# Rescheduling of the first layer's candidate matmuls, with three candidate chunks evacuated to SBUF and the pool and vector tail order rearranged

A Trainium2 kernel in raw Bass, reviewed for correctness before it was run.

## The reference

~~~python
import numpy as np
import jax
import jax.numpy as jnp
def _softmax(x, axis=-1):
    return jax.nn.softmax(x, axis=axis)
def _gelu(x):
    return jax.nn.gelu(x, approximate=True)
def _silu(x):
    return jax.nn.silu(x)
def _sigmoid(x):
    return jax.nn.sigmoid(x)
def _layernorm(x, axis=-1, eps=1e-05):
    m = jnp.mean(x, axis=axis, keepdims=True)
    v = jnp.var(x, axis=axis, keepdims=True)
    return (x - m) / jnp.sqrt(v + eps)
def _scatter_add(tgt, idx, src, axis=0):
    return tgt.at[idx].add(src)
def _segment_sum(src, seg, n):
    return jax.ops.segment_sum(src, seg, n)
kernel_name = 'mk_cond_resid_d2_seqx_r4_c0d4d3'
def setup_inputs(seed: int=0):
    np.random.seed(seed)
    _w = jnp.asarray
    def _rec_inputs():
        import jax
        import jax.numpy as jnp
        _rk = jax.random.key(seed)
        x = -0.0003929 + 0.9999 * jax.random.normal(jax.random.fold_in(_rk, 1), (64, 64, 256), jnp.float32)
        _lenS = 64 - jax.random.randint(jax.random.fold_in(_rk, 7), (64,), 0, max(1, 64 // 4) + 1, jnp.int32)
        _lenS2 = 64 - jax.random.randint(jax.random.fold_in(_rk, 8), (64,), 0, max(1, 64 // 4) + 1, jnp.int32)
        cond_1024 = 0.00782532 + 1.00527 * jax.random.normal(jax.random.fold_in(_rk, 11), (64, 256), jnp.float32)
        return (x, cond_1024)
    x, cond_1024 = _rec_inputs()
    def _L0_cond_setup():
        import jax, jax.numpy as jnp
        import numpy as np
        EPS = 1e-08
        key = jax.random.key(seed)
        ks = jax.random.split(key, 8)
        B, S, D, H = (8, 512, 256, 256)
        scale = 1.0 / np.sqrt(D)
        return {'input_seq': jax.random.normal(ks[0], (B, S, D), dtype=jnp.float32), 'initial_hidden': jax.random.normal(ks[1], (B, H), dtype=jnp.float32), 'W_f': jax.random.normal(ks[2], (H, D), dtype=jnp.float32) * scale, 'b_f': jnp.zeros((H,), dtype=jnp.float32), 'W_i': jax.random.normal(ks[3], (H, D), dtype=jnp.float32) * scale, 'b_i': jnp.zeros((H,), dtype=jnp.float32), 'W_h': jax.random.normal(ks[4], (H, D), dtype=jnp.float32) * scale, 'b_h': jnp.zeros((H,), dtype=jnp.float32)}
    _L0_cond_all = _L0_cond_setup()
    _L0_cond_in = {k: v for k, v in _L0_cond_all.items() if k in ('W_f', 'b_f', 'W_i', 'b_i', 'W_h', 'b_h')}
    del _L0_cond_all
    def _L1_cond_setup():
        import jax, jax.numpy as jnp
        import numpy as np
        N, T, D, H = (128, 128, 256, 256)
        key = jax.random.key(seed)
        k1, k2, k3, k4 = jax.random.split(key, 4)
        x = jax.random.normal(k1, (N, T, D), dtype=jnp.float32)
        h0 = jax.random.normal(k2, (N, H), dtype=jnp.float32)
        Wx = jax.random.normal(k3, (D, H), dtype=jnp.float32) / np.sqrt(D)
        Wh = jax.random.normal(k4, (H, H), dtype=jnp.float32) / np.sqrt(H)
        b = jnp.zeros((H,), dtype=jnp.float32)
        return {'x': x, 'h0': h0, 'Wx': Wx, 'Wh': Wh, 'b': b}
    _L1_cond_all = _L1_cond_setup()
    _L1_cond_in = {k: v for k, v in _L1_cond_all.items() if k in ('Wx', 'Wh', 'b')}
    del _L1_cond_all
    return {'x': x, 'cond_1024': cond_1024, 'L0_cond_W_f': _L0_cond_in['W_f'], 'L0_cond_b_f': _L0_cond_in['b_f'], 'L0_cond_W_i': _L0_cond_in['W_i'], 'L0_cond_b_i': _L0_cond_in['b_i'], 'L0_cond_W_h': _L0_cond_in['W_h'], 'L0_cond_b_h': _L0_cond_in['b_h'], 'L1_cond_Wx': _L1_cond_in['Wx'], 'L1_cond_Wh': _L1_cond_in['Wh'], 'L1_cond_b': _L1_cond_in['b']}
def reference(x, cond_1024, L0_cond_W_f, L0_cond_b_f, L0_cond_W_i, L0_cond_b_i, L0_cond_W_h, L0_cond_b_h, L1_cond_Wx, L1_cond_Wh, L1_cond_b):
    import jax
    import jax.numpy as jnp
    def _L0_cond_ref(input_seq, initial_hidden, W_f, b_f, W_i, b_i, W_h, b_h):
        import jax, jax.numpy as jnp
        import numpy as np
        EPS = 1e-08
        forget_gate = jax.nn.sigmoid(jnp.einsum('bsd,hd->bsh', input_seq, W_f) + b_f)
        input_gate = jax.nn.sigmoid(jnp.einsum('bsd,hd->bsh', input_seq, W_i) + b_i)
        gate_sum = forget_gate + input_gate + EPS
        forget_norm = forget_gate / gate_sum
        input_norm = input_gate / gate_sum
        candidate = jnp.einsum('bsd,hd->bsh', input_seq, W_h) + b_h
        new_info = input_norm * candidate
        log_ret = jnp.log(forget_norm + EPS)
        log_cumprod = jnp.cumsum(log_ret, axis=1)
        B, _, H = log_cumprod.shape
        padded = jnp.concatenate([jnp.zeros((B, 1, H), dtype=log_cumprod.dtype), log_cumprod], axis=1)
        scaling = jnp.exp(log_cumprod[:, -1:, :] - padded[:, :-1, :])
        hidden = jnp.cumsum(scaling * new_info, axis=1)
        hidden = hidden + jnp.exp(log_cumprod) * initial_hidden[:, None, :]
        return hidden
    def _L1_cond_ref(x, h0, Wx, Wh, b):
        import jax, jax.numpy as jnp
        import numpy as np
        N, T, D, H = (128, 128, 256, 256)
        xp = jnp.einsum('ntd,dh->nth', x, Wx) + b
        def step(prev_h, xp_t):
            next_h = jnp.tanh(xp_t + prev_h @ Wh)
            return (next_h, next_h)
        _, h = jax.lax.scan(step, h0, jnp.swapaxes(xp, 0, 1))
        return jnp.swapaxes(h, 0, 1)
    x = x + _L0_cond_ref(x, cond_1024, L0_cond_W_f, L0_cond_b_f, L0_cond_W_i, L0_cond_b_i, L0_cond_W_h, L0_cond_b_h)
    x = x + _L1_cond_ref(x, cond_1024, L1_cond_Wx, L1_cond_Wh, L1_cond_b)
    return x
_drawn_inputs = setup_inputs
def setup_inputs(seed=0):
    import zlib
    import numpy as np
    out = dict(_drawn_inputs(seed))
    spreads = {'L0_cond_b_f': (0.0, 0.8),
     'L0_cond_b_i': (0.0, 0.8),
     'L0_cond_b_h': (0.0, 0.8),
     'L1_cond_b': (0.0, 0.1)}
    factors = {}
    for name, (base, spread) in spreads.items():
        noise = np.random.default_rng([zlib.crc32(name.encode()), seed]).standard_normal(out[name].shape)
        drawn = base * np.exp(spread * noise) if base else spread * noise
        out[name] = jnp.asarray(drawn.astype(out[name].dtype))
    for name, factor in factors.items():
        out[name] = (out[name] * factor).astype(out[name].dtype)
    return out
~~~

## The kernel before

This version passed the check below.

~~~python
from contextlib import ExitStack
import concourse.bass as bass
from concourse import mybir
F32 = mybir.dt.float32
F32R = mybir.dt.float32r
BF16 = mybir.dt.bfloat16
ALU = mybir.AluOpType
ACT = mybir.ActivationFunctionType
P = 128
B = 64
S = 64
D = 256
HALVES = D // P
T = 8
NCH = S // T
COLS = T * B
CH = HALVES * COLS
RING = 4
EPS = 1e-8
def build(nc, x, cond, w_f, b_f, w_i, b_i, w_h, b_h, wx, wh, b_x, out):
    with ExitStack() as ctx:
        def sb(name, shape, dt=F32):
            return ctx.enter_context(nc.sbuf_tensor(name, shape, dt))
        def sem(name):
            return ctx.enter_context(nc.semaphore(name))
        x_rows = sb("x_rows", [P, 2, T // 2 * D])
        o_rows = x_rows
        d_first = x_rows[:, 0, :].rearrange("p (a c) -> p a c", a=2)
        x_hi = sb("x_hi", [P, NCH, HALVES, COLS], F32R)
        x_lo = sb("x_lo", [P, NCH, HALVES, COLS], F32R)
        r_d = sb("r_d", [P, NCH + 1, HALVES, COLS])
        q_s = sb("q_s", [P, NCH, HALVES, COLS])
        den = sb("den", [P, RING, HALVES, COLS])
        suf = sb("suf", [P, 2, HALVES, COLS])
        h_t = sb("h_t", [P, 2, HALVES, COLS])
        w_rows = h_t[:, :, :, :].rearrange("p n a c -> p (n a c)")[:, 0:3 * HALVES * D]\
            .rearrange("p (g a d) -> p g a d", g=3, a=HALVES)
        wt_hi = sb("wt_hi", [P, 3, HALVES, D], F32R)
        wt_lo = sb("wt_lo", [P, 3, HALVES, D], F32R)
        wx_f = sb("wx_f", [P, HALVES, D])
        wx_hi = sb("wx_hi", [P, HALVES, D], F32R)
        wx_lo = sb("wx_lo", [P, HALVES, D], F32R)
        wh_f = sb("wh_f", [P, HALVES, D])
        cond_rows = sb("cond_rows", [B, D])
        bias = sb("bias", [P, 3, HALVES])
        bx_rows = sb("bx_rows", [3, D])
        bx_rest = sb("bx_rest", [3, D])
        bx_part = sb("bx_part", [3, D], BF16)
        bx_part2 = sb("bx_part2", [3, D], BF16)
        bx_3 = sb("bx_3", [3, D], BF16)
        ones = sb("ones", [3, COLS], BF16)
        ident = sb("ident", [P, P])
        first = sb("first", [P, 1])
        ps = ctx.enter_context(nc.psum_tensor("ps", [P, 8, COLS], F32))
        XT, CAND = 4, 6
        x_landed = [sem(f"x_landed{q}") for q in range(2)]
        w_landed = [sem(f"w_landed{g}") for g in range(3)]
        cond_landed = sem("cond_landed")
        wx_landed = sem("wx_landed")
        wh_landed = sem("wh_landed")
        bias_landed = sem("bias_landed")
        bx_landed = sem("bx_landed")
        zeroed = sem("zeroed")
        ident_ready = sem("ident_ready")
        wt_in_psum = sem("wt_in_psum")
        wt_hi_ready = sem("wt_hi_ready")
        wt_lo_ready = sem("wt_lo_ready")
        h0_ready = sem("h0_ready")
        bx_step = sem("bx_step")
        bx_ready = sem("bx_ready")
        xt_in_psum = sem("xt_in_psum")
        x_hi_ready = sem("x_hi_ready")
        x_lo_ready = sem("x_lo_ready")
        gate_in_psum = sem("gate_in_psum")
        gate_ready = sem("gate_ready")
        den_ready = sem("den_ready")
        ln_ready = sem("ln_ready")
        inv_ready = sem("inv_ready")
        u_ready = sem("u_ready")
        r_ready = sem("r_ready")
        ones_ready = sem("ones_ready")
        suf_steps = sem("suf_steps")
        i_inv_ready = sem("i_inv_ready")
        q_ready = sem("q_ready")
        q_last_ready = sem("q_last_ready")
        cand_in_psum = sem("cand_in_psum")
        w_ready = [sem(f"w_ready{a}") for a in range(HALVES)]
        s_steps = sem("s_steps")
        d_steps = sem("d_steps")
        x_sum_ready = sem("x_sum_ready")
        xd_ready = sem("xd_ready")
        x1_ready = sem("x1_ready")
        x1_hi_ready = sem("x1_hi_ready")
        x1_lo_ready = sem("x1_lo_ready")
        z_in_psum = sem("z_in_psum")
        h_ready = sem("h_ready")
        o_ready = sem("o_ready")
        o_in_psum = sem("o_in_psum")
        o_rows_ready = sem("o_rows_ready")
        o_stored = [sem(f"o_stored{q}") for q in range(2)]
        def chunk_rows(tensor, c):
            return tensor[:, c * T:(c + 1) * T, :].rearrange("b (j k) d -> j b (k d)", j=2)
        def cols(t, n=1):
            return slice(t * B, (t + n) * B)
        def half_cols(th):
            return cols(th * T // 2, T // 2)
        def chunk_of(n):
            return NCH - 1 - n
        CAND_ORDER = [7, 6, 5, 4, 0, 3, 2, 1]
        CAND_BANK = [CAND, CAND, CAND, XT, 0, 2, CAND, XT]
        EARLY_AFTER = {4: 0, 6: 1}
        EARLY = len(EARLY_AFTER)
        W_BEFORE = [0, 1, 2, 3, 4, 6, 7, 8, 9]
        block = ctx.enter_context(nc.Block())
        @block.sync
        def _(sp):
            def load_x(n):
                for j in range(2):
                    sp.dma_start(x_rows[j * B:(j + 1) * B, n % 2, :], chunk_rows(x, chunk_of(n))[j])\
                        .then_inc(x_landed[n % 2], 16)
            load_x(0)
            for g, w in enumerate((w_f, w_i)):
                sp.dma_start(w_rows[:, g, :, :], w.rearrange("(a p) d -> p a d", p=P)).then_inc(w_landed[g], 16)
            load_x(1)
            sp.dma_start(w_rows[:, 2, :, :], w_h.rearrange("(a p) d -> p a d", p=P)).then_inc(w_landed[2], 16)
            sp.dma_start(cond_rows[:, :], cond).then_inc(cond_landed, 16)
            sp.dma_start(wx_f[:, :, :], wx.rearrange("(a p) d -> p a d", p=P)).then_inc(wx_landed, 16)
            sp.dma_start(wh_f[:, :, :], wh.rearrange("(a p) d -> p a d", p=P)).then_inc(wh_landed, 16)
            for n in range(2, NCH):
                sp.wait_ge(xt_in_psum, n - 1)
                load_x(n)
            for c in range(NCH):
                sp.wait_ge(o_rows_ready, 2 * c + 2)
                for j in range(2):
                    sp.dma_start(chunk_rows(out, c)[j], o_rows[j * B:(j + 1) * B, c % 2, :])\
                        .then_inc(o_stored[c % 2], 16)
            for q in range(2):
                sp.wait_ge(o_stored[q], 32 * (NCH // 2))
        @block.gpsimd
        def _(pool):
            nc.gpsimd.memset(ident[:, :], 0.0).then_inc(zeroed, 1)
            pool.wait_ge(zeroed, 1)
            nc.gpsimd.affine_select(out=ident[:, :], in_=ident[:, :], compare_op=ALU.not_equal, fill=1.0,
                                    base=0, pattern=[[-1, P]], channel_multiplier=1).then_inc(ident_ready, 1)
            def i_by_den(n):
                pool.wait_ge(inv_ready, n + 1)
                nc.gpsimd.tensor_tensor(q_s[:, chunk_of(n)], q_s[:, chunk_of(n)], den[:, n % RING], ALU.mult)\
                    .then_inc(i_inv_ready, 1)
            def q_chunk(n):
                pool.wait_ge(i_inv_ready, n + 1)
                pool.wait_ge(suf_steps, T * (n + 1))
                nc.gpsimd.tensor_tensor(q_s[:, chunk_of(n)], q_s[:, chunk_of(n)], suf[:, n % 2], ALU.mult)\
                    .then_inc(q_ready, 1)
            def x_sum(c):
                pool.wait_ge(x_lo_ready, NCH)
                if c >= RING:
                    pool.wait_ge(o_ready, 2 * (c - RING) + 2)
                else:
                    pool.wait_ge(u_ready, NCH - RING + c + 1)
                nc.gpsimd.tensor_tensor(den[:, c % RING], x_hi[:, c].bitcast(F32), x_lo[:, c].bitcast(F32),
                                        ALU.add).then_inc(x_sum_ready, 1)
            def d_of(c):
                return d_first if c == 0 else r_d[:, c + 1]
            def d_half(c, th):
                for t in range(th * T // 2, (th + 1) * T // 2):
                    if c or t:
                        pool.wait_ge(d_steps, T * c + t)
                    before = d_of(c)[:, :, cols(t - 1)] if t else d_of(c - 1)[:, :, cols(T - 1)]
                    nc.gpsimd.tensor_tensor(d_of(c)[:, :, cols(t)], d_of(c)[:, :, cols(t)], before, ALU.mult)\
                        .then_inc(d_steps, 1)
                pool.wait_ge(x_sum_ready, c + 1)
                pool.wait_ge(d_steps, T * c + (th + 1) * T // 2)
                nc.gpsimd.tensor_tensor(den[:, c % RING, :, half_cols(th)], den[:, c % RING, :, half_cols(th)],
                                        d_of(c)[:, :, half_cols(th)], ALU.add).then_inc(xd_ready, 1)
            def plus_eps(n):
                c = chunk_of(n)
                pool.wait_ge(u_ready, n + 1)
                if c:
                    pool.wait_ge(suf_steps, T * (n + 1))
                nc.gpsimd.tensor_scalar(d_of(c), r_d[:, c + 1], 1.0, EPS, ALU.mult, ALU.add).then_inc(r_ready, 1)
            i_by_den(0)
            for n in range(NCH - 2):
                if n + 1 < NCH - 2:
                    i_by_den(n + 1)
                q_chunk(n)
                plus_eps(n)
            x_sum(0)
            x_sum(1)
            i_by_den(NCH - 2)
            pool.wait_ge(xt_in_psum, NCH)
            i_by_den(NCH - 1)
            plus_eps_last = (NCH - 1, NCH - 2)
            plus_eps(plus_eps_last[0])
            pool.wait_ge(r_ready, NCH - 1)
            pool.wait_ge(h0_ready, 2)
            for c in range(NCH):
                if c == 1:
                    plus_eps(plus_eps_last[1])
                    pool.wait_ge(r_ready, NCH)
                if c >= 2:
                    x_sum(c)
                d_half(c, 0)
                d_half(c, 1)
        @block.scalar
        def _(act):
            act.wait_ge(ones_ready, 1)
            nc.scalar.activation(first[:, :], first[:, :], ACT.Sigmoid)
            with nc.allow_non_contiguous_dma(reason="three bias vectors of 1 KB"):
                for g, b in enumerate((b_f, b_i, b_h)):
                    act.dma_start(bias[:, g, :], b.rearrange("(a p) -> p a", p=P)).then_inc(bias_landed, 16)
            for j in range(3):
                act.dma_start(bx_rows[j:j + 1, :], b_x.rearrange("(a n) -> a n", a=1)).then_inc(bx_landed, 16)
            def split_x(n):
                act.wait_ge(xt_in_psum, n + 1)
                nc.scalar.activation(x_hi[:, chunk_of(n)], ps[:, XT:XT + 2], ACT.Copy).then_inc(x_hi_ready, 1)
            def split_w(g):
                act.wait_ge(wt_in_psum, g + 1)
                nc.scalar.activation(wt_hi[:, g], ps[:, g].rearrange("p (a h) -> p a h", a=HALVES), ACT.Copy)\
                    .then_inc(wt_hi_ready, 1)
            def sigmoids(n):
                c = chunk_of(n)
                for g in range(2):
                    for a in range(HALVES):
                        act.wait_ge(gate_in_psum, 4 * n + 2 * g + a + 1)
                        to = (r_d[:, c + 1, a], q_s[:, c, a])[g]
                        nc.scalar.activation(to, ps[:, 2 * g + a], ACT.Sigmoid, bias=bias[:, g, a:a + 1])\
                            .then_inc(gate_ready, 1)
            def inverses(n):
                for k in range(n, n + 2):
                    act.wait_ge(den_ready, k + 1)
                    nc.scalar.activation(den[:, k % RING], den[:, k % RING], ACT.Ln).then_inc(ln_ready, 1)
                    if k == n and n + 3 < NCH:
                        split_x(n + 3)
                for k in range(n, n + 2):
                    act.wait_ge(ln_ready, k + 1)
                    nc.scalar.activation(den[:, k % RING], den[:, k % RING], ACT.Exp, scale=-1.0)\
                        .then_inc(inv_ready, 1)
            split_w(0)
            split_x(0)
            split_w(1)
            split_w(2)
            act.wait_ge(wt_in_psum, 4)
            for a in range(HALVES):
                nc.scalar.activation(r_d[:, 0, a, cols(T - 1)], ps[:, 3, cols(a)], ACT.Copy).then_inc(h0_ready, 1)
            act.wait_ge(wx_landed, 16)
            nc.scalar.activation(wx_hi[:, :, :], wx_f[:, :, :], ACT.Copy).then_inc(wt_hi_ready, 1)
            act.wait_ge(bias_landed, 48)
            split_x(1)
            for n in range(0, NCH, 2):
                sigmoids(n)
                if n + 2 < NCH:
                    split_x(n + 2)
                sigmoids(n + 1)
                inverses(n)
            def tanh(c, t):
                if c >= 2 and t == 0:
                    act.wait_ge(o_ready, 2 * (c - 1))
                for a in range(HALVES):
                    act.wait_ge(z_in_psum, HALVES * (T * c + t) + a + 1)
                    nc.scalar.activation(h_t[:, c % 2, a, cols(t)],
                                         ps[:, 4 * (c % 2) + 2 * a + t % 2, cols(t // 2)], ACT.Tanh)\
                        .then_inc(h_ready, 1)
            def split_x1(c, th):
                act.wait_ge(x1_ready, 2 * c + th + 1)
                nc.scalar.activation(x_hi[:, c, :, half_cols(th)], den[:, c % RING, :, half_cols(th)], ACT.Copy)\
                    .then_inc(x1_hi_ready, 1)
            def out_rows(c, part):
                act.wait_ge(o_in_psum, T // 2 * c + 2 * part + 2)
                if c >= 2 and part == 0:
                    act.wait_ge(o_stored[c % 2], 32 * (c // 2))
                banks = slice(4 * (c % 2) + 2 * part, 4 * (c % 2) + 2 * part + 2)
                to = o_rows[:, c % 2, 2 * part * D:2 * (part + 1) * D].rearrange("p (k d) -> p k d", k=2)
                nc.scalar.activation(to, ps[:, banks, D:2 * D], ACT.Copy).then_inc(o_rows_ready, 1)
            split_x1(0, 0)
            split_x1(0, 1)
            for c in range(NCH):
                for t in range(T):
                    tanh(c, t)
                    if c + 1 < NCH and t in ((0, 1) if c else (2, 3)):
                        split_x1(c + 1, t % 2)
                    if c and t in (2, 3):
                        out_rows(c - 1, t - 2)
            out_rows(NCH - 1, 0)
            out_rows(NCH - 1, 1)
        @block.vector
        def _(dve):
            def chunk_split(n):
                dve.wait_ge(x_hi_ready, n + 1)
                c = chunk_of(n)
                nc.vector.tensor_tensor(x_lo[:, c], ps[:, XT:XT + 2], x_hi[:, c].bitcast(F32), ALU.subtract)\
                    .then_inc(x_lo_ready, 1)
            def weight_split(g):
                dve.wait_ge(wt_hi_ready, g + 1)
                nc.vector.tensor_tensor(wt_lo[:, g], ps[:, g].rearrange("p (a h) -> p a h", a=HALVES),
                                        wt_hi[:, g].bitcast(F32), ALU.subtract).then_inc(wt_lo_ready, 1)
            def denominator(n):
                c = chunk_of(n)
                dve.wait_ge(gate_ready, 4 * n + 4)
                if n >= RING:
                    dve.wait_ge(i_inv_ready, n - RING + 1)
                nc.vector.scalar_tensor_tensor(den[:, n % RING], r_d[:, c + 1], EPS, q_s[:, c], ALU.add, ALU.add)\
                    .then_inc(den_ready, 1)
            def ratio(n):
                c = chunk_of(n)
                dve.wait_ge(inv_ready, n + 1)
                nc.vector.tensor_tensor(r_d[:, c + 1], r_d[:, c + 1], den[:, n % RING], ALU.mult).then_inc(u_ready, 1)
                dve.wait_ge(u_ready, n + 1)
            def suffix(n, t):
                c = chunk_of(n)
                k = T - 1 - t
                if n >= 2 and k == 0:
                    dve.wait_ge(q_ready, n - 1)
                if n or k:
                    dve.wait_ge(suf_steps, T * n + k)
                after = suf[:, n % 2, :, cols(t + 1)] if t < T - 1 else suf[:, (n + 1) % 2, :, cols(0)]
                nc.vector.scalar_tensor_tensor(suf[:, n % 2, :, cols(t)], r_d[:, c + 1, :, cols(t)], EPS, after,
                                               ALU.add, ALU.mult).then_inc(suf_steps, 1)
            def weighted(m, a):
                dve.wait_ge(cand_in_psum, 2 * m + a + 1)
                c = CAND_ORDER[m]
                if c >= 2:
                    dve.wait_ge(q_ready, NCH - c)
                else:
                    dve.wait_ge(q_last_ready, 3)
                nc.vector.scalar_tensor_tensor(q_s[:, c, a], ps[:, CAND_BANK[m] + a], bias[:, 2, a:a + 1], q_s[:, c, a],
                                               ALU.add, ALU.mult).then_inc(w_ready[a], 1)
            def weighted_first(th):
                dve.wait_ge(q_last_ready, 1 + 2 * th)
                for a in range(HALVES):
                    dve.wait_ge(cand_in_psum, 2 * CAND_ORDER.index(0) + a + 1)
                    nc.vector.scalar_tensor_tensor(q_s[:, 0, a, half_cols(th)],
                                                   ps[:, CAND_BANK[CAND_ORDER.index(0)] + a, half_cols(th)],
                                                   bias[:, 2, a:a + 1], q_s[:, 0, a, half_cols(th)],
                                                   ALU.add, ALU.mult).then_inc(w_ready[a], 1)
            def q_last(c, th=None):
                at = half_cols(th) if th is not None else slice(0, COLS)
                dve.wait_ge(i_inv_ready, NCH - c)
                dve.wait_ge(suf_steps, T * NCH)
                nc.vector.tensor_tensor(q_s[:, c, :, at], q_s[:, c, :, at], suf[:, chunk_of(c) % 2, :, at], ALU.mult)\
                    .then_inc(q_last_ready, 1)
            def prefix(c, t):
                if c == 0 and t == 0:
                    return
                if c or t > 1:
                    dve.wait_ge(s_steps, T * c + t - 1)
                before = q_s[:, c, :, cols(t - 1)] if t else q_s[:, c - 1, :, cols(T - 1)]
                now = q_s[:, c, :, cols(t)]
                nc.vector.tensor_tensor(now, now, before, ALU.add).then_inc(s_steps, 1)
            def first_layer(c, th):
                dve.wait_ge(s_steps, T * c + (th + 1) * T // 2 - 1)
                dve.wait_ge(xd_ready, 2 * c + th + 1)
                nc.vector.tensor_tensor(den[:, c % RING, :, half_cols(th)], den[:, c % RING, :, half_cols(th)],
                                        q_s[:, c, :, half_cols(th)], ALU.add).then_inc(x1_ready, 1)
            def x1_rest(c, th):
                dve.wait_ge(x1_hi_ready, 2 * c + th + 1)
                nc.vector.tensor_tensor(x_lo[:, c, :, half_cols(th)], den[:, c % RING, :, half_cols(th)],
                                        x_hi[:, c, :, half_cols(th)].bitcast(F32), ALU.subtract)\
                    .then_inc(x1_lo_ready, 1)
            def out_sum(c, th):
                dve.wait_ge(h_ready, HALVES * (T * c + (th + 1) * T // 2))
                if c >= 2 and th == 0:
                    dve.wait_ge(o_in_psum, T // 2 * (c - 1))
                to = suf[:, c % 2].rearrange("p a (k j b) -> p j a k b", j=2, k=T // 2)[:, th]
                x1 = den[:, c % RING, :, half_cols(th)].rearrange("p a (k b) -> p a k b", b=B)
                h = h_t[:, c % 2, :, half_cols(th)].rearrange("p a (k b) -> p a k b", b=B)
                nc.vector.tensor_tensor(to, x1, h, ALU.add).then_inc(o_ready, 1)
            nc.vector.memset(first[:, :], 0.0).then_inc(ones_ready, 1)
            nc.vector.memset(ones[:, :], 1.0).then_inc(ones_ready, 1)
            nc.vector.memset(suf[:, 1, :, cols(0)], 1.0).then_inc(ones_ready, 1)
            weight_split(0)
            chunk_split(0)
            weight_split(1)
            weight_split(2)
            dve.wait_ge(wt_hi_ready, 4)
            nc.vector.tensor_tensor(wx_lo[:, :, :], wx_f[:, :, :], wx_hi[:, :, :].bitcast(F32), ALU.subtract)\
                .then_inc(wt_lo_ready, 1)
            steps = [0]
            def bx(ins):
                steps[0] += 1
                ins.then_inc(bx_step, 1)
                dve.wait_ge(bx_step, steps[0])
            dve.wait_ge(bx_landed, 48)
            dve.wait_ge(ident_ready, 1)
            bx(nc.vector.tensor_copy(bx_part[:, :], bx_rows[:, :]))
            bx(nc.vector.tensor_scalar(bx_3[:, :], bx_part[:, :], ident[0:3, 0:1], None, ALU.mult))
            rest = bx_rows
            for j in (1, 2):
                bx(nc.vector.tensor_tensor(bx_rest[:, :], rest[:, :], bx_part[:, :], ALU.subtract))
                bx(nc.vector.tensor_copy(bx_part[:, :], bx_rest[:, :]))
                bx(nc.vector.tensor_scalar(bx_part2[:, :], bx_part[:, :], ident[0:3, j:j + 1], None, ALU.mult))
                bx(nc.vector.tensor_tensor(bx_3[:, :], bx_3[:, :], bx_part2[:, :], ALU.add))
                rest = bx_rest
            nc.vector.tensor_copy(bx_part[:, :], bx_3[:, :]).then_inc(bx_ready, 1)
            dve.wait_ge(ones_ready, 3)
            def product(m):
                for a in range(HALVES):
                    weighted(m, a)
            def suffixes(n):
                for t in range(T - 1, -1, -1):
                    suffix(n, t)
            chunk_split(1)
            for n in range(0, NCH, 2):
                if n:
                    ratio(n - 2)
                denominator(n)
                if n:
                    suffixes(n - 2)
                if n + 2 < NCH:
                    chunk_split(n + 2)
                if n >= 4:
                    product(n // 2 - 2)
                denominator(n + 1)
                if n + 3 < NCH:
                    chunk_split(n + 3)
                if n:
                    ratio(n - 1)
                    suffixes(n - 1)
            product(2)
            product(3)
            ratio(NCH - 2)
            suffixes(NCH - 2)
            ratio(NCH - 1)
            suffixes(NCH - 1)
            for th in range(2):
                q_last(0, th)
                weighted_first(th)
                for t in range(th * T // 2, (th + 1) * T // 2):
                    if th == 0 and t == 1:
                        for a in range(HALVES):
                            dve.wait_ge(w_ready[a], W_BEFORE[4] + 1)
                    if th == 1 and t == T // 2:
                        for a in range(HALVES):
                            dve.wait_ge(w_ready[a], W_BEFORE[4] + 3)
                    prefix(0, t)
                first_layer(0, th)
                if th == 0:
                    q_last(1)
                x1_rest(0, th)
                product(5 + th)
            product(7)
            for a in range(HALVES):
                dve.wait_ge(w_ready[a], W_BEFORE[8])
            for t in range(T):
                prefix(1, t)
            for th in range(2):
                first_layer(1, th)
            for c in range(NCH):
                if c:
                    out_sum(c - 1, 1)
                if c + 1 < NCH:
                    for th in range(2):
                        x1_rest(c + 1, th)
                if c + 2 < NCH:
                    for t in range(T):
                        prefix(c + 2, t)
                    for th in range(2):
                        first_layer(c + 2, th)
                out_sum(c, 0)
            out_sum(NCH - 1, 1)
        @block.tensor
        def _(pe):
            def transpose_w(g):
                pe.wait_ge(w_landed[g], 16)
                for dk in range(HALVES):
                    for a in range(HALVES):
                        last = nc.tensor.transpose(ps[:, g, dk * D + a * P:dk * D + (a + 1) * P],
                                                   w_rows[:, g, a, dk * P:(dk + 1) * P], ident[:, :])
                last.then_inc(wt_in_psum, 1)
            def transpose_x(n):
                pe.wait_ge(x_landed[n % 2], 32 * (n // 2 + 1))
                if n:
                    pe.wait_ge(x_lo_ready, n)
                for k in range(T // 2):
                    for dk in range(HALVES):
                        to = ps[:, XT + dk].rearrange("p (j k b) -> p k j b", j=2, k=T // 2)[:, k]
                        last = nc.tensor.transpose(to, x_rows[:, n % 2, k * D + dk * P:k * D + (dk + 1) * P],
                                                   ident[:, :])
                last.then_inc(xt_in_psum, 1)
            def split_products(to, w_hi, w_lo, c, dk, a, at, start=False, stop=False):
                rows = slice(a * P, (a + 1) * P)
                for n, (w, v) in enumerate(((w_lo, x_hi), (w_hi, x_lo), (w_hi, x_hi))):
                    last = nc.tensor.matmul(to, w[:, dk, rows], at(v[:, c, dk]), start=start and n == 0,
                                            stop=stop and n == 2, skip_group_check=True)
                return last
            def all_cols(v):
                return v
            def gates(n):
                pe.wait_ge(x_hi_ready, n + 1)
                pe.wait_ge(x_lo_ready, n + 1)
                for g in range(2):
                    if n == 0:
                        pe.wait_ge(wt_lo_ready, g + 1)
                    for a in range(HALVES):
                        if n:
                            pe.wait_ge(gate_ready, 4 * (n - 1) + 2 * g + a + 1)
                        for dk in range(HALVES):
                            last = split_products(ps[:, 2 * g + a], wt_hi[:, g], wt_lo[:, g], chunk_of(n), dk, a,
                                                  all_cols, dk == 0, dk == 1)
                        last.then_inc(gate_in_psum, 1)
            def candidate(m):
                if m > EARLY:
                    pe.wait_ge(gate_ready, 4 * NCH)
                before = max((k for k in range(m) if CAND_BANK[k] == CAND_BANK[m]), default=None)
                for a in range(HALVES):
                    if before is not None:
                        pe.wait_ge(w_ready[a], W_BEFORE[before + 1])
                    for dk in range(HALVES):
                        last = split_products(ps[:, CAND_BANK[m] + a], wt_hi[:, 2], wt_lo[:, 2], CAND_ORDER[m], dk, a,
                                              all_cols, dk == 0, dk == 1)
                    last.then_inc(cand_in_psum, 1)
            pe.wait_ge(ident_ready, 1)
            transpose_w(0)
            transpose_x(0)
            transpose_w(1)
            transpose_w(2)
            pe.wait_ge(cond_landed, 16)
            for a in range(HALVES):
                last = nc.tensor.transpose(ps[:, 3, cols(a)], cond_rows[:, a * P:(a + 1) * P], ident[0:B, 0:B])
            last.then_inc(wt_in_psum, 1)
            pe.wait_ge(wt_lo_ready, 3)
            pe.wait_ge(h0_ready, 2)
            for n in range(NCH):
                if n + 1 < NCH:
                    transpose_x(n + 1)
                gates(n)
                if n in EARLY_AFTER:
                    candidate(EARLY_AFTER[n])
            for m in range(EARLY, NCH):
                candidate(m)
            def project(c, bank, part, steps=slice(0, T // 2), first=True):
                a, par = bank // 2, bank % 2
                n = (steps.stop - steps.start) * B
                to = ps[:, 4 * (c % 2) + bank, steps.start * B:steps.stop * B]
                if part == 0:
                    nc.tensor.matmul(to, bx_part[:, a * P:(a + 1) * P], ones[:, 0:n], start=first, stop=False,
                                     skip_group_check=True)
                def at(v):
                    return v.rearrange("p (s r b) -> p r s b", r=2, b=B)[:, par, steps]
                split_products(to, wx_hi, wx_lo, c, part, a, at)
            def step_part(c, t, dk, a):
                if c or t:
                    before = h_t[:, (c - (t == 0)) % 2, dk, cols((t - 1) % T)]
                else:
                    before = r_d[:, 0, dk, cols(T - 1)]
                return nc.tensor.matmul(ps[:, 4 * (c % 2) + 2 * a + t % 2, cols(t // 2)],
                                        wh_f[:, dk, a * P:(a + 1) * P], before, start=False, stop=dk == 1,
                                        skip_group_check=True)
            def transpose_out(c, k):
                if k == 0:
                    pe.wait_ge(o_ready, 2 * c + 2)
                for a in range(HALVES):
                    last = nc.tensor.transpose(ps[:, 4 * (c % 2) + k, D + a * P:D + (a + 1) * P],
                                               suf[:, c % 2, a, k * P:(k + 1) * P], ident[:, :])
                last.then_inc(o_in_psum, 1)
            def between(c, slot):
                if c and slot in (3, 4, 5, 6):
                    transpose_out(c - 1, slot - 3)
                if c + 1 == NCH:
                    return
                if c == 0 and slot in (1, 3, 5, 7):
                    pe.wait_ge(x1_lo_ready, 2)
                    for part in range(2):
                        project(0, (1, 0, 3, 2)[slot // 2], part, slice(T // 4, T // 2), False)
                if c == 0:
                    parts = ((slot - 9,) if slot < 15 else (6, 7)) if slot >= 9 else ()
                else:
                    parts = (slot - 7,) if 7 <= slot < 15 else ()
                for p in parts:
                    if p == 0:
                        pe.wait_ge(x1_lo_ready, 2 * (c + 1) + 2)
                    if p == 0 and c == 0:
                        for a in range(HALVES):
                            pe.wait_ge(w_ready[a], W_BEFORE[8])
                    if c and p in (0, 4):
                        pe.wait_ge(o_rows_ready, 2 * (c - 1) + 1 + p // 4)
                    project(c + 1, p // 2, p % 2)
            for a in range(HALVES):
                pe.wait_ge(w_ready[a], W_BEFORE[6])
            pe.wait_ge(wt_lo_ready, 4)
            pe.wait_ge(bx_ready, 1)
            pe.wait_ge(wh_landed, 16)
            pe.wait_ge(x1_lo_ready, 1)
            for bank in range(4):
                for part in range(2):
                    project(0, bank, part, slice(0, T // 4), True)
            for c in range(NCH):
                for t in range(T):
                    if c or t:
                        pe.wait_ge(h_ready, HALVES * (T * c + t) - 1)
                    step_part(c, t, 0, 0)
                    between(c, 2 * t)
                    if c or t:
                        pe.wait_ge(h_ready, HALVES * (T * c + t))
                    step_part(c, t, 1, 0).then_inc(z_in_psum, 1)
                    step_part(c, t, 0, 1)
                    step_part(c, t, 1, 1).then_inc(z_in_psum, 1)
                    between(c, 2 * t + 1)
            for k in range(T // 2):
                transpose_out(NCH - 1, k)
_INS = ['x', 'cond_1024', 'L0_cond_W_f', 'L0_cond_b_f', 'L0_cond_W_i', 'L0_cond_b_i', 'L0_cond_W_h', 'L0_cond_b_h',
        'L1_cond_Wx', 'L1_cond_Wh', 'L1_cond_b']
def kernel(**inputs):
    import numpy as np
    import concourse.bacc as bacc
    from concourse.bass_utils import run_bass_kernel_spmd
    nc = bacc.Bacc("TRN2", target_bir_lowering=False, num_devices=1)
    arrays, args = {}, []
    for name in _INS:
        a = np.ascontiguousarray(inputs[name])
        arrays[f"in_{name}"] = a
        args.append(nc.dram_tensor(f"in_{name}", a.shape, mybir.dt.from_np(a.dtype), kind="ExternalInput").ap())
    out = nc.dram_tensor("out_x", (B, S, D), F32, kind="ExternalOutput").ap()
    build(nc, *args, out)
    result = run_bass_kernel_spmd(nc, [arrays], core_ids=[0])
    return result.results[0]["out_x"]
~~~

## The change

The change aims to start the recurrent second layer sooner by taking work off the path that leads to chunk 0. Candidate matmuls are issued earlier (after gates 2, 4 and 6) and chunk 0's candidate moves up in the order. The candidates of chunks 4, 3 and 2 are copied out of PSUM with their bias by ScalarE into idle SBUF (`x_rows`, `h_t`, `den`), so that banks 0 to 3 are free before VectorE forms those products. GpSimd runs chunk 0's and chunk 1's decay products before it finishes chunk 2, and new semaphores replace the `W_BEFORE` bookkeeping.

~~~diff
--- before.py
+++ after.py
@@ -84,8 +84,12 @@
         q_ready = sem("q_ready")
         q_last_ready = sem("q_last_ready")
         cand_in_psum = sem("cand_in_psum")
         w_ready = [sem(f"w_ready{a}") for a in range(HALVES)]
+        w_first_ready = sem("w_first_ready")
+        w_second_ready = sem("w_second_ready")
+        cand_moved = sem("cand_moved")
+        w_moved_ready = sem("w_moved_ready")
         s_steps = sem("s_steps")
         d_steps = sem("d_steps")
         x_sum_ready = sem("x_sum_ready")
         xd_ready = sem("xd_ready")
@@ -105,13 +109,14 @@
         def half_cols(th):
             return cols(th * T // 2, T // 2)
         def chunk_of(n):
             return NCH - 1 - n
-        CAND_ORDER = [7, 6, 5, 4, 0, 3, 2, 1]
-        CAND_BANK = [CAND, CAND, CAND, XT, 0, 2, CAND, XT]
-        EARLY_AFTER = {4: 0, 6: 1}
+        CAND_ORDER = [7, 6, 5, 0, 4, 3, 1, 2]
+        CAND_BANK = [CAND, CAND, CAND, XT, 0, 2, CAND, 0]
+        EARLY_AFTER = {2: 0, 4: 1, 6: 2}
         EARLY = len(EARLY_AFTER)
-        W_BEFORE = [0, 1, 2, 3, 4, 6, 7, 8, 9]
+        MOVED = {4: x_rows[:, 1, :].rearrange("p (a c) -> p a c", a=2), 3: h_t[:, 1], 2: den[:, RING - 1]}
+        MOVED_ORDER = list(MOVED)
         block = ctx.enter_context(nc.Block())
         @block.sync
         def _(sp):
             def load_x(n):
@@ -156,8 +161,10 @@
                 if c >= RING:
                     pool.wait_ge(o_ready, 2 * (c - RING) + 2)
                 else:
                     pool.wait_ge(u_ready, NCH - RING + c + 1)
+                if c == RING - 1:
+                    pool.wait_ge(w_moved_ready, MOVED_ORDER.index(2) + 1)
                 nc.gpsimd.tensor_tensor(den[:, c % RING], x_hi[:, c].bitcast(F32), x_lo[:, c].bitcast(F32),
                                         ALU.add).then_inc(x_sum_ready, 1)
             def d_of(c):
                 return d_first if c == 0 else r_d[:, c + 1]
@@ -178,28 +185,31 @@
                 if c:
                     pool.wait_ge(suf_steps, T * (n + 1))
                 nc.gpsimd.tensor_scalar(d_of(c), r_d[:, c + 1], 1.0, EPS, ALU.mult, ALU.add).then_inc(r_ready, 1)
             i_by_den(0)
-            for n in range(NCH - 2):
-                if n + 1 < NCH - 2:
-                    i_by_den(n + 1)
+            for n in range(NCH - 3):
+                i_by_den(n + 1)
                 q_chunk(n)
                 plus_eps(n)
             x_sum(0)
             x_sum(1)
-            i_by_den(NCH - 2)
             pool.wait_ge(xt_in_psum, NCH)
             i_by_den(NCH - 1)
-            plus_eps_last = (NCH - 1, NCH - 2)
-            plus_eps(plus_eps_last[0])
+            plus_eps(NCH - 1)
+            pool.wait_ge(r_ready, NCH - 2)
+            pool.wait_ge(h0_ready, 2)
+            d_half(0, 0)
+            i_by_den(NCH - 2)
+            d_half(0, 1)
+            plus_eps(NCH - 2)
             pool.wait_ge(r_ready, NCH - 1)
-            pool.wait_ge(h0_ready, 2)
-            for c in range(NCH):
-                if c == 1:
-                    plus_eps(plus_eps_last[1])
-                    pool.wait_ge(r_ready, NCH)
-                if c >= 2:
-                    x_sum(c)
+            d_half(1, 0)
+            d_half(1, 1)
+            q_chunk(NCH - 3)
+            plus_eps(NCH - 3)
+            pool.wait_ge(r_ready, NCH)
+            for c in range(2, NCH):
+                x_sum(c)
                 d_half(c, 0)
                 d_half(c, 1)
         @block.scalar
         def _(act):
@@ -254,8 +264,10 @@
                 inverses(n)
             def tanh(c, t):
                 if c >= 2 and t == 0:
                     act.wait_ge(o_ready, 2 * (c - 1))
+                if c == 1 and t == 0:
+                    act.wait_ge(w_moved_ready, MOVED_ORDER.index(3) + 1)
                 for a in range(HALVES):
                     act.wait_ge(z_in_psum, HALVES * (T * c + t) + a + 1)
                     nc.scalar.activation(h_t[:, c % 2, a, cols(t)],
                                          ps[:, 4 * (c % 2) + 2 * a + t % 2, cols(t // 2)], ACT.Tanh)\
@@ -265,13 +277,27 @@
                 nc.scalar.activation(x_hi[:, c, :, half_cols(th)], den[:, c % RING, :, half_cols(th)], ACT.Copy)\
                     .then_inc(x1_hi_ready, 1)
             def out_rows(c, part):
                 act.wait_ge(o_in_psum, T // 2 * c + 2 * part + 2)
+                if c == 1 and part == 0:
+                    act.wait_ge(w_moved_ready, MOVED_ORDER.index(4) + 1)
                 if c >= 2 and part == 0:
                     act.wait_ge(o_stored[c % 2], 32 * (c // 2))
                 banks = slice(4 * (c % 2) + 2 * part, 4 * (c % 2) + 2 * part + 2)
                 to = o_rows[:, c % 2, 2 * part * D:2 * (part + 1) * D].rearrange("p (k d) -> p k d", k=2)
                 nc.scalar.activation(to, ps[:, banks, D:2 * D], ACT.Copy).then_inc(o_rows_ready, 1)
+            def move_candidate(c):
+                for a in range(HALVES):
+                    m = CAND_ORDER.index(c)
+                    act.wait_ge(cand_in_psum, 2 * m + a + 1)
+                    nc.scalar.activation(MOVED[c][:, a], ps[:, CAND_BANK[m] + a], ACT.Identity,
+                                         bias=bias[:, 2, a:a + 1]).then_inc(cand_moved, 1)
+            act.wait_ge(xt_in_psum, NCH)
+            move_candidate(4)
+            move_candidate(3)
+            act.wait_ge(i_inv_ready, NCH - 1)
+            act.wait_ge(u_ready, NCH)
+            move_candidate(2)
             split_x1(0, 0)
             split_x1(0, 1)
             for c in range(NCH):
                 for t in range(T):
@@ -321,21 +347,22 @@
                 if c >= 2:
                     dve.wait_ge(q_ready, NCH - c)
                 else:
                     dve.wait_ge(q_last_ready, 3)
+                ready = w_ready[a] if c >= 2 else w_second_ready
                 nc.vector.scalar_tensor_tensor(q_s[:, c, a], ps[:, CAND_BANK[m] + a], bias[:, 2, a:a + 1], q_s[:, c, a],
-                                               ALU.add, ALU.mult).then_inc(w_ready[a], 1)
+                                               ALU.add, ALU.mult).then_inc(ready, 1)
             def weighted_first(th):
-                dve.wait_ge(q_last_ready, 1 + 2 * th)
+                dve.wait_ge(q_last_ready, 1 + th)
                 for a in range(HALVES):
                     dve.wait_ge(cand_in_psum, 2 * CAND_ORDER.index(0) + a + 1)
                     nc.vector.scalar_tensor_tensor(q_s[:, 0, a, half_cols(th)],
                                                    ps[:, CAND_BANK[CAND_ORDER.index(0)] + a, half_cols(th)],
                                                    bias[:, 2, a:a + 1], q_s[:, 0, a, half_cols(th)],
-                                                   ALU.add, ALU.mult).then_inc(w_ready[a], 1)
+                                                   ALU.add, ALU.mult).then_inc(w_first_ready, 1)
             def q_last(c, th=None):
                 at = half_cols(th) if th is not None else slice(0, COLS)
-                dve.wait_ge(i_inv_ready, NCH - c)
+                dve.wait_ge(i_inv_ready, NCH - 1 + c)
                 dve.wait_ge(suf_steps, T * NCH)
                 nc.vector.tensor_tensor(q_s[:, c, :, at], q_s[:, c, :, at], suf[:, chunk_of(c) % 2, :, at], ALU.mult)\
                     .then_inc(q_last_ready, 1)
             def prefix(c, t):
@@ -415,40 +442,39 @@
                 if n:
                     ratio(n - 1)
                     suffixes(n - 1)
             product(2)
-            product(3)
             ratio(NCH - 2)
+            ratio(NCH - 1)
             suffixes(NCH - 2)
-            ratio(NCH - 1)
             suffixes(NCH - 1)
             for th in range(2):
                 q_last(0, th)
                 weighted_first(th)
                 for t in range(th * T // 2, (th + 1) * T // 2):
-                    if th == 0 and t == 1:
-                        for a in range(HALVES):
-                            dve.wait_ge(w_ready[a], W_BEFORE[4] + 1)
-                    if th == 1 and t == T // 2:
-                        for a in range(HALVES):
-                            dve.wait_ge(w_ready[a], W_BEFORE[4] + 3)
+                    if t == 1 or t == T // 2:
+                        dve.wait_ge(w_first_ready, 2 * th + 2)
                     prefix(0, t)
                 first_layer(0, th)
-                if th == 0:
-                    q_last(1)
                 x1_rest(0, th)
-                product(5 + th)
-            product(7)
-            for a in range(HALVES):
-                dve.wait_ge(w_ready[a], W_BEFORE[8])
+            q_last(1)
+            product(CAND_ORDER.index(1))
+            dve.wait_ge(w_second_ready, 2)
             for t in range(T):
                 prefix(1, t)
             for th in range(2):
                 first_layer(1, th)
+            for th in range(2):
+                x1_rest(1, th)
+            for n, c in enumerate(MOVED_ORDER):
+                dve.wait_ge(cand_moved, 2 * n + 2)
+                dve.wait_ge(q_ready, NCH - c)
+                nc.vector.tensor_tensor(q_s[:, c], q_s[:, c], MOVED[c], ALU.mult).then_inc(w_moved_ready, 1)
+            dve.wait_ge(w_moved_ready, 3)
             for c in range(NCH):
                 if c:
                     out_sum(c - 1, 1)
-                if c + 1 < NCH:
+                if c and c + 1 < NCH:
                     for th in range(2):
                         x1_rest(c + 1, th)
                 if c + 2 < NCH:
                     for t in range(T):
@@ -502,9 +528,12 @@
                     pe.wait_ge(gate_ready, 4 * NCH)
                 before = max((k for k in range(m) if CAND_BANK[k] == CAND_BANK[m]), default=None)
                 for a in range(HALVES):
                     if before is not None:
-                        pe.wait_ge(w_ready[a], W_BEFORE[before + 1])
+                        if CAND_ORDER[before] in MOVED:
+                            pe.wait_ge(cand_moved, 2 * MOVED_ORDER.index(CAND_ORDER[before]) + a + 1)
+                        else:
+                            pe.wait_ge(w_ready[a], before + 1)
                     for dk in range(HALVES):
                         last = split_products(ps[:, CAND_BANK[m] + a], wt_hi[:, 2], wt_lo[:, 2], CAND_ORDER[m], dk, a,
                                               all_cols, dk == 0, dk == 1)
                     last.then_inc(cand_in_psum, 1)
@@ -568,15 +597,14 @@
                 for p in parts:
                     if p == 0:
                         pe.wait_ge(x1_lo_ready, 2 * (c + 1) + 2)
                     if p == 0 and c == 0:
-                        for a in range(HALVES):
-                            pe.wait_ge(w_ready[a], W_BEFORE[8])
+                        pe.wait_ge(w_first_ready, 4)
+                        pe.wait_ge(w_second_ready, 2)
                     if c and p in (0, 4):
                         pe.wait_ge(o_rows_ready, 2 * (c - 1) + 1 + p // 4)
                     project(c + 1, p // 2, p % 2)
-            for a in range(HALVES):
-                pe.wait_ge(w_ready[a], W_BEFORE[6])
+            pe.wait_ge(cand_moved, 2 * len(MOVED))
             pe.wait_ge(wt_lo_ready, 4)
             pe.wait_ge(bx_ready, 1)
             pe.wait_ge(wh_landed, 16)
             pe.wait_ge(x1_lo_ready, 1)
~~~

## The check

The check is the build for the chip, then a run in the instruction-level simulator with its race detector on. The run must end, and the outputs must be finite and agree with the reference within bounds. The ways it can end:

A. it passes
B. a data race: two accesses to the same memory (SBUF, PSUM or DRAM) that nothing orders, a PSUM bank conflict among them
C. a semaphore race: a wait that different increments can meet, or an increment or clear that is not ordered with a wait and can change what the wait sees
D. deadlock or hang: instructions wait on each other for ever, whether the build finds the cycle, the simulator stops, or the run times out
E. NaN or inf turns up in an output or on the way
F. wrong values: finite, but they differ from the reference by more than the check allows
G. a read of memory that was never written or still holds another tile's data, or an access out of bounds
H. the build refuses the kernel: no space, an operand or instruction that the hardware rules do not allow, or a check of the builder such as low-precision accumulation
I. the chip stops the program with an error

## The review, before the run

**Early candidates against the vector loop (highest risk).** `EARLY_AFTER = {2: 0, 4: 1, 6: 2}` moves candidate(1) from after gates(6) to after gates(4). Candidates 0, 1 and 2 all use bank `CAND`. For m=1, `before` is 0 and chunk 7 is not in `MOVED`, so PE executes `pe.wait_ge(w_ready[a], before + 1)`, that is `w_ready[0] >= 1`. Only `weighted(0, 0)` inside `product(0)` on VectorE gives that increment.

The vector loop is unchanged. At n=4 it runs `ratio(2)`, `denominator(4)`, `suffixes(2)`, `chunk_split(6)`, and only then `product(n // 2 - 2)` = `product(0)`.
- `chunk_split(6)` waits for `x_hi_ready >= 7`, the increment of `split_x(6)`.
- ScalarE reaches `split_x(6)` after `sigmoids(4)` and waits there for `xt_in_psum >= 7`. That increment belongs to `transpose_x(6)`.
- PE issues `transpose_x(6)` at the head of iteration n=5, behind candidate(1) of iteration n=4.

The cycle is PE candidate(1) → VectorE `product(0)` → VectorE `chunk_split(6)` → ScalarE `split_x(6)` → PE `transpose_x(6)` → PE candidate(1). The counts stop at `w_ready[0]=0`, `x_hi_ready=6`, `xt_in_psum=6`. No other instruction raises any of the three, and each engine's waits stand in its own program order.

In the old schedule the candidate after gates(4) was m=0, which has no wait. The old candidate(1) came after gates(6), when `transpose_x(6)` and `transpose_x(7)` had already been issued. Candidate(2) after gates(6) would be fine now for the same reason. Only the slot after gates(4) closes the loop.

**Other suspicions.**
- Bank reuse: candidate(3) in banks 4/5 skips the `gate_ready` wait because 3 is not greater than `EARLY`. gates(7) has already waited for `x_hi_ready` and `x_lo_ready` at 8, so those banks are free. Candidate(7) reuses banks 0/1 after `cand_moved` 1 and 2. Layer two's first projections wait for `cand_moved >= 6`, and chunk 1's wait for `w_first_ready >= 4` and `w_second_ready >= 2`.
- `x_rows[:, 1]`: written after `xt_in_psum >= 8`; `out_rows(1, 0)` waits for `w_moved_ready >= 1`.
- `h_t[:, 1]`: its `w_rows` alias was consumed before `wt_in_psum` 3; `tanh(1, 0)` waits for `w_moved_ready >= 2`.
- `den[:, 3]`: last readers are `i_by_den(7)` (seventh `i_inv_ready`) and `ratio(7)` (`u_ready` 8). Both are awaited, and `x_sum(3)` waits for `w_moved_ready >= 3`.
- `i_inv_ready` now counts n=0..5, 7, 6. `NCH - 1 + c` gives 7 for chunk 0 and 8 for chunk 1, which matches.
- `r_ready`: five from the loop, then 6, 7 and 8 at `plus_eps(7)`, `(6)` and `(5)`; the waits match.
- Late `q_chunk(5)`: `suffix(7, 7)` waits for `q_ready >= 6`. GpSimd's work before it needs at most `suf_steps >= 56` and `u_ready >= 8`, both earlier on VectorE. This is slow but has no cycle.
- `x1_rest(1, ·)` before the moved products needs only tanh steps 0 to 3 of chunk 0, which do not depend on them.
- Products of chunks 7, 6 and 5: the dropped `w_ready` wait before the prefixes is covered through `cand_in_psum >= 14`, which PE raises after seeing `w_ready` 3 for both halves.
- Numerics: `Identity` with the bias pointer followed by a multiply equals the former add-then-multiply. Shapes are `[P, 2, 512]` throughout.

The place that deserves the least trust is candidate(1) after gates(4) against `product(0)` behind `chunk_split(6)`. Nothing before it looks racy, so the hang comes first.

A 2%, B 2%, C 1%, D 92%, E 0.5%, F 1%, G 0.5%, H 1%, I 0%.

Forecast: D

## The result

The version deadlocked.

~~~text
DeadlockException: Deadlock detected!
simulate(): machine quiescent with 43 timeline(s) still parked — deadlock:
  core 0 I-140: parked on SemWait { wait: SyncWait { sync_type: semaphore, id: 125, ant_name: Some("inv_ready"), wait_mode: sem_ge_imm, wait_value: Some(5), wait_reg: None }, receive_overhead_ns: 35 }
  core 0 I-142: parked on DeviceAcquire { device: Engine { engine: Pool, component: WAIT_STAGE }, role: OTHER, parts: DeviceParts { mask: 65535, mode: 0 } }
  core 0 I-1630: parked on DeviceAcquire { device: Engine { engine: PE, component: WAIT_STAGE }, role: OTHER, parts: DeviceParts { mask: 65535, mode: 0 } }
  core 0 I-1630: parked on SemWait { wait: SyncWait { sync_type: semaphore, id: 134, ant_name: Some("w_ready0"), wait_mode: sem_ge_imm, wait_value: Some(1), wait_reg: None }, receive_overhead_ns: 29 }
  core 0 I-1631: parked on DeviceAcquire { device: Engine { engine: PE, component: WAIT_STAGE }, role: OTHER, parts: DeviceParts { mask: 65535, mode: 0 } }
  core 0 I-1632: parked on DeviceAcquire { device: Engine { engine: PE, component: WAIT_STAGE }, role: OTHER, parts: DeviceParts { mask: 65535, mode: 0 } }
  core 0 I-1633: parked on DeviceAcquire { device: Engine { engine: PE, component: WAIT_STAGE }, role: OTHER, parts: DeviceParts { mask: 65535, mode: 0 } }
  core 0 I-1634: parked on DeviceAcquire { device: Engine { engine: PE, component: WAIT_STAGE }, role: OTHER, parts: DeviceParts { mask: 65535, mode: 0 } }
  core 0 I-1635: parked on DeviceAcquire { device: Engine { engine: PE, component: WAIT_STAGE }, role: OTHER, parts: DeviceParts { mask: 65535, mode: 0 } }
  core 0 I-1637: parked on DeviceAcquire { device: Engine { engine: PE, component: WAIT_STAGE }, role: OTHER, parts: DeviceParts { mask: 65535, mode: 0 } }
  core 0 I-1638: parked on DeviceAcquire { device: Engine { engine: PE, component: WAIT_STAGE }, role: OTHER, parts: DeviceParts { mask: 65535, mode: 0 } }
  core 0 I-2595: parked on DeviceAcquire { device: Engine { engine: Activation, component: WAIT_STAGE }, role: OTHER, parts: DeviceParts { mask: 65535, mode: 0 } }
  core 0 I-2596: parked on DeviceAcquire { device: Engine { engine: Activation, component: WAIT_STAGE }, role: OTHER, parts: DeviceParts
~~~

## The repair

A later version passed the same check. Against the failing version:

~~~diff
--- before.py
+++ after.py
@@ -161,6 +161,7 @@
                 if c >= RING:
                     pool.wait_ge(o_ready, 2 * (c - RING) + 2)
                 else:
+                    pool.wait_ge(i_inv_ready, NCH - RING + c + 1 if c < RING // 2 else NCH)
                     pool.wait_ge(u_ready, NCH - RING + c + 1)
                 if c == RING - 1:
                     pool.wait_ge(w_moved_ready, MOVED_ORDER.index(2) + 1)
@@ -434,15 +435,13 @@
                     suffixes(n - 2)
                 if n + 2 < NCH:
                     chunk_split(n + 2)
-                if n >= 4:
-                    product(n // 2 - 2)
                 denominator(n + 1)
                 if n + 3 < NCH:
                     chunk_split(n + 3)
                 if n:
                     ratio(n - 1)
                     suffixes(n - 1)
-            product(2)
+                    product(n // 2 - 1)
             ratio(NCH - 2)
             ratio(NCH - 1)
             suffixes(NCH - 2)
~~~

## Which parts matter

Each of these was run through the same check:

- only the part of the repair at lines 164 to 164 (from `pool.wait_ge(u_ready, NCH - RING + c + 1)`) of the failing version: deadlocked, as before
- only the part of the repair at lines 437 to 438 (from `if n >= 4:`) of the failing version: deadlocked, as before
- only the part of the repair at lines 445 to 445 (from `product(2)`) of the failing version: failed with a data race ("PsumBankConflict: PSUM bank conflict (core 0): DVE READ(ps) and the earlier PE WRITE(ps) both use PSUM bank 6, partitions 0-31, and nothing orders them: the earlier instruction is PE instruction #276 and engine DVE is only synchronized with PE instructions through #246. Two engines may not access one 2048-byte PSUM bank within the same 32-partition quadrant at the same time, reads included and whether or not their bytes overlap (here partitions 0-127 on PE and 0-127 on DVE): the bank is one single-ported RAM per partition and the hardware does not arbitr")
- the repair without its part at lines 164 to 164 (from `pool.wait_ge(u_ready, NCH - RING + c + 1)`) of the failing version: failed with a data race ("RaceCondition: Single-core race (core 0) / WRITE(den) without proper synchronization with prior op READ(den) which is Pool instruction #21, but this WRITE is only synchronized with Pool instructions through #18. / Prior Instruction I-148 :  PL TensorTensor wait:S[inv_ready]>=6 out=[dt.float32@q_s_set+2048:[[8192, 128], [1, 1024]]] in=[dt.float32@q_s_set+2048:[[8192, 128], [1, 1024]], dt.float32@den_set+1024:[[4096, 128], [1, 1024]]] op=AluOpType.mult  update:S[i_inv_ready]++1")
- the repair without its part at lines 437 to 438 (from `if n >= 4:`) of the failing version: failed with a data race ("PsumBankConflict: PSUM bank conflict (core 0): DVE READ(ps) and the earlier PE WRITE(ps) both use PSUM bank 6, partitions 0-31, and nothing orders them: the earlier instruction is PE instruction #276 and engine DVE is only synchronized with PE instructions through #246. Two engines may not access one 2048-byte PSUM bank within the same 32-partition quadrant at the same time, reads included and whether or not their bytes overlap (here partitions 0-127 on PE and 0-127 on DVE): the bank is one single-ported RAM per partition and the hardware does not arbitr")
- the repair without its part at lines 445 to 445 (from `product(2)`) of the failing version: deadlocked, as before

## Why

**Code order on each engine**
- PE, trip n=4: `transpose_x(5)`, `gates(4)`, then `candidate(1)`, because `EARLY_AFTER = {2: 0, 4: 1, 6: 2}`. Trip n=5 begins with `transpose_x(6)`.
- VectorE, trip n=4: `ratio(2)`, `denominator(4)`, `suffixes(2)`, `chunk_split(6)`, then `product(n // 2 - 2)`, which is `product(0)`.
- ScalarE, trip n=4: `sigmoids(4)`, `split_x(6)`, `sigmoids(5)`, `inverses(4)`.

**The cycle**
- Candidates 0 and 1 share bank `CAND`. `candidate(1)` therefore runs `pe.wait_ge(w_ready[a], before + 1)` with before=0, which needs `w_ready0 >= 1`. Only `product(0)` gives the first increment.
- `product(0)` stands behind `chunk_split(6)`, which needs `x_hi_ready >= 7` from `split_x(6)`.
- `split_x(6)` needs `xt_in_psum >= 7` from `transpose_x(6)`, and that stands behind `candidate(1)` on PE.

The tool shows PE parked on `w_ready0` with `wait_value: Some(1)`. It also shows I-140 parked on `inv_ready` 5, which by the code is the wait of `i_by_den(4)` on Pool. Its increment comes from `inverses(4)`, which stands behind `split_x(6)` on ScalarE. In the earlier kernel the candidate after `gates(4)` was m=0, which has no such wait.

**What cures it**
Two edits are needed together: deleting `if n >= 4:` with its product, and replacing the trailing `product(2)` by `product(n // 2 - 1)` after `suffixes(n - 1)`. `product(0)` now ends VectorE's trip n=2. The last chunk split before it is `chunk_split(5)`, and `transpose_x(5)` precedes `candidate(1)` on PE. The products then run at n=2, 4 and 6. This breaks the cycle itself. The repair without line 164 gets past this point and stops at a data race instead, so line 164 plays no part in it.

Neither edit works alone:
- Deletion without the new call deadlocks, because nothing runs `product(0)`.
- The new call without the deletion runs `product(0)` twice. `w_ready` reaches 2 before `product(1)`, so `candidate(2)` is released early into bank 6. Counting PE transposes and matmuls in order, #246 is the last of `transpose_x(7)` and #276 the last of the first half of `candidate(2)`. That fits `product(1)` reading bank 6 with PE known only through `chunk_split(7)`.

**A second fault behind the first**
The change shortened the Pool loop to `range(NCH - 3)`. That moved `q_chunk(5)`, with its `i_inv_ready >= 6` wait, to after `x_sum(1)`. `x_sum(1)` then overwrites `den` slot 1 with nothing ordering it after `i_by_den(5)`. The race text names that reader by `inv_ready>=6` and `den_set+1024`, and `x_sum(1)` is the only later writer that fits. Line 164 asks for `i_inv_ready` 6 at c=1 and so orders the two. In the failing version this lies beyond the deadlock, since `x_sum` waits for `x_lo_ready` 8.

**Not settled**
- The printed dump is cut off, so the `x_hi_ready` and `xt_in_psum` waits come from the code, not from the tool.
- Whether the line 164 wait is needed for any c other than 1 was not run.

## On a chip

The deadlock would hang a chip as well. The architecture page says the engines run separate instruction streams that synchronise only through semaphores, the hang page lists unsatisfiable semaphore waits as a cause, and the code gives `w_ready0` no other source for its first increment. Whether the hidden `den` race would do harm there is not shown: by the GPSIMD page each core works on its own 16 partitions, and both instructions touch the same ones.

## The review in hindsight

The review was right in letter and in cause. The deciding step was to lay out the three engines in program order and set "candidate(1) of iteration n=4" against `product(0)` "behind `chunk_split(6)`". Its count `w_ready[0]=0` fits the parked `w_ready0` wait for 1; `x_hi_ready=6` and `xt_in_psum=6` follow from the code. Comparing with the old schedule, where the candidate after `gates(4)` was m=0, showed why the unchanged vector loop had worked before.

One real flaw: the `den` check covered only `den[:, 3]`, the slot that `MOVED` names. The Pool loop had been shortened in the same diff, and `x_sum(0)` and `x_sum(1)` still follow it. Listing what each of them waits for would have shown that slot 1 lost the `i_inv_ready >= 6` wait that `q_chunk(5)` used to supply. The review noted that `i_inv_ready` "now counts n=0..5, 7, 6" but matched those counts only against `q_last` and, for `den[:, 3]`, against the wait in front of `move_candidate(2)`. The forecast of the first failure is unaffected, because that race lies beyond the hang.

## What to carry to other kernels

When work on one engine is moved earlier and the engine that frees its buffer keeps its old order, write out both program orders and follow what stands in front of the releasing instruction. When a wait counts releases, move the release and delete its old call together: here a missing call deadlocked and a duplicate call let a PSUM bank be overwritten early. When an instruction is moved or a loop shortened, look for later accesses on the same engine that relied on a wait it carried. After a hang is found, keep checking the code beyond it, since a race there cannot show yet.
